# A change to a kernel

A Trainium2 kernel in raw Bass. Each change is traced through the code before it is run; then its result is given, and at the end why.

## The kernel

This version passes the check below. Parts that the changes do not touch are left out, as marked.

~~~python
import concourse.bass as bass
from concourse import mybir
from contextlib import ExitStack
P = 128
HD = 16
BLOCK = 16
VW = 32
CH = 512
PARTS = 3
Q_PARTS = (0, 0, 1, 1, 0, 2)
K_PARTS = (0, 1, 0, 1, 2, 0)
STACK = len(Q_PARTS) * HD
SHIFT_ROWS = 2
LO_SCALE = 2.0 ** 11
def adaln_block_kernel(nc, x_in, w_in, offs, amps, sharp, w_gate, w_up, w_down, c_in, wmod, out):
    fp32, bf16, fp16, i32 = mybir.dt.float32, mybir.dt.bfloat16, mybir.dt.float16, mybir.dt.int32
    ALU, ACT, AX = mybir.AluOpType, mybir.ActivationFunctionType, mybir.AxisListType
    B, L, D = x_in.shape
    H, KG = offs.shape
    FF = w_gate.shape[0]
    NT = L // P
    NC = L // CH
    TPC = CH // P
# ... lines 24 to 27 left out
    GW = G2 // P
# ... lines 29 to 41 left out
    with ctx:
        def sem(name):
            return ctx.enter_context(nc.semaphore(name))
        def held(stack):
            return lambda name, shape, dt: stack.enter_context(nc.sbuf_tensor(name, shape, dt))
        def psum(stack):
            return lambda name, shape, dt: stack.enter_context(nc.psum_tensor(name, shape, dt))
        START = 2
        ready = lambda i: i + START + 1
        free2 = lambda i: i + START - 1
        free1 = lambda i: i + START
        def chain(eng, done, base):
            count = [0]
            def link(ins):
                count[0] += 1
                ins.then_inc(done, 1)
                eng.wait_ge(done, base + count[0])
                return count[0]
            return link
# ... lines 61 to 66 stand in the diff
        ln_tmp = keep("ln_tmp", [P, 5, T], fp32)
        rstd = keep("rstd", [P, T], fp32)
        nmr = keep("nmr", [P, T], fp32)
        wguT = keep("wguT", [P, FC, 2 * FF], fp32)
        wdT = keep("wdT", [P, FT, D], fp32)
        def ln_statistics(dve, link, s_var, s_sqrt, turn):
# ... lines 73 to 79 left out
            nc.vector.scalar_tensor_tensor(out=var, in0=sq, scalar=0.25, in1=m2,
                                           op0=ALU.mult, op1=ALU.add).then_inc(s_var, 1)
# ... lines 82 to 98 left out
        with ExitStack() as st:
# ... lines 100 to 109 left out
            s_xin = sem("s_xin")
            s_win = sem("s_win")
            s_small = sem("s_small")
            s_consts = sem("s_consts")
            s_pool1 = sem("s_pool1")
            s_dve1 = sem("s_dve1")
            s_silu = sem("s_silu")
            s_rep = sem("s_rep")
            s_modp = sem("s_modp")
            s_modr = sem("s_modr")
            s_grel = sem("s_grel")
            s_gexp = sem("s_gexp")
            s_gout = sem("s_gout")
            s_var = sem("s_var")
# ... lines 124 to 130 stand in the diff
            s_fte = sem("s_fte")
            s_fload = sem("s_fload")
            s_fq = sem("s_fq")
            with ExitStack() as st1:
                sb1, ps1 = held(st1), psum(st1)
                NG = H * KG
                rel_i = sb1("rel_i", [P, GW], i32)
                rel = sb1("rel", [P, GW], fp32)
                par = sb1("par", [P, 3, NG], fp32)
                bump = sb1("bump", [P, NG, GW], fp32)
                bump2 = sb1("bump2", [P, NG, GW], fp32)
# ... lines 142 to 147 stand in the diff
                    @block.sync
                    def _(sp):
                        with sp.Fori(0, B) as b:
                            for q in range(NC):
                                sp.dma_start(X[:, bass.ds(b * NT + q * TPC, TPC), :],
                                             x_in[bass.ds(b, 1), q * CH:(q + 1) * CH, :].rearrange(
                                                 "a (t p) d -> p (a t) d", p=P)).then_inc(s_xin, 16)
                    @block.scalar
                    def _(act):
                        act.dma_start(par[:, 0, :], offs.rearrange("h k -> (h k)").partition_broadcast(P)).then_inc(s_small, 16)
                        act.dma_start(par[:, 1, :], sharp.rearrange("h k -> (h k)").partition_broadcast(P)).then_inc(s_small, 16)
                        act.dma_start(par[:, 2, :], amps.rearrange("h k -> (h k)").partition_broadcast(P)).then_inc(s_small, 16)
                        with nc.allow_non_contiguous_dma(reason="1024 values of c"):
                            for f in range(FC):
                                act.dma_start(c_raw[:, f, :], c_in[:, f * P:(f + 1) * P].rearrange(
                                    "b p -> p b")).then_inc(s_small, 16)
                        act.dma_start(w_raw[:], w_in.rearrange("(t p) d -> p t d", p=P)).then_inc(s_win, 16)
                        act.dma_start(wmod_sb[:], wmod.rearrange("(f p) n -> p f n", p=P)).then_inc(s_win, 16)
                        act.wait_ge(s_small, (3 + FC) * 16)
                        nc.scalar.activation(c_act[:], c_raw[:], ACT.Silu).then_inc(s_silu, 1)
                        for t in range(3 * D // P):
                            act.wait_ge(s_wt, t + 1)
                            nc.scalar.copy(winT[:, :, t * P:(t + 1) * P], pt[t % 2][:, :, 0:P]).then_inc(s_wte, 1)
                        act.wait_ge(s_grel, 1)
                        nc.scalar.activation(bump2[:], bump[:], ACT.Exp).then_inc(s_gexp, 1)
                        act.wait_ge(s_var, 1)
                        nc.scalar.activation(ln_tmp[:, 1, :], ln_tmp[:, 4, :], ACT.Sqrt).then_inc(s_sqrt, 1)
                    @block.gpsimd
                    def _(pool):
                        nc.gpsimd.memset(ident[:], 0.0)
                        nc.gpsimd.memset(revid[:], 0.0)
                        nc.gpsimd.iota(rel_i[:], pattern=[[1, GW]], base=-(L - 1), channel_multiplier=GW).then_inc(s_pool1, 1)
                        pool.wait_ge(s_pool1, 1)
                        nc.gpsimd.affine_select(out=ident[:], in_=ident[:], compare_op=ALU.not_equal, fill=1.0,
                                                base=0, pattern=[[-1, P]], channel_multiplier=1)
                        nc.gpsimd.affine_select(out=revid[:], in_=revid[:], compare_op=ALU.not_equal, fill=1.0,
                                                base=-(P - 1), pattern=[[1, P]], channel_multiplier=1).then_inc(s_consts, 1)
                    @block.vector
                    def _(dve):
                        link = chain(dve, s_dve1, 0)
                        dve.wait_ge(s_silu, 1)
                        nc.vector.tensor_copy(c_rep[:], c_act[:].unsqueeze(3).broadcast_to((P, FC, B, P))).then_inc(s_rep, 1)
# ... lines 190 to 194 left out
                        wide = lambda k: par[:, k, :].unsqueeze(2).broadcast_to((P, NG, GW))
                        link(nc.vector.tensor_tensor(bump[:], wide(0), rel[:].unsqueeze(1).broadcast_to((P, NG, GW)), ALU.subtract))
                        link(nc.vector.tensor_tensor(bump2[:], bump[:], wide(1), ALU.mult))
                        nc.vector.tensor_tensor(bump[:], bump2[:], bump[:], ALU.mult).then_inc(s_grel, 1)
                        dve.wait_ge(s_gexp, 1)
                        link(nc.vector.tensor_tensor(bump[:], bump2[:], wide(2), ALU.mult))
# ... lines 201 to 207 stand in the diff
                                dve.wait_ge(s_modp, k + 1)
                                src, dst = pm[k % 2][:, 0, 0:D], mod_row[:, slot, b, :]
                                if fix == "as is":
                                    nc.vector.tensor_copy(dst, src).then_inc(s_modr, 1)
                                elif fix == "one more":
                                    nc.vector.tensor_scalar_add(dst, src, 1.0).then_inc(s_modr, 1)
                                else:
# ... lines 215 to 221 left out
                                    nc.vector.tensor_tensor(dst, sgn[:, 0:D], dst, ALU.mult).then_inc(s_modr, 1)
                                k += 1
                        for piece in range(2):
                            for f in range(FC):
                                dve.wait_ge(s_modp, k + 1)
                                src, dst = pm[k % 2][:, 0, 0:B], mod_col[:, piece, f, :]
                                nc.vector.tensor_scalar_add(dst, src, float(piece)).then_inc(s_modr, 1)
                                k += 1
                        dve.wait_ge(s_xin, 16 * B * NC)
# ... lines 231 to 235 left out
                        dve.wait_ge(s_modr, 4 * B + 2 * FC + T // 2)
                        ln_statistics(dve, link, s_var, s_sqrt, 1)
                    @block.tensor
                    def _(pe):
# ... lines 240 to 259 left out
                        for piece in range(2):
                            for fo in range(FC):
                                pe.wait_ge(s_modr, k - 1)
                                for f in range(FC):
                                    last = nc.tensor.matmul(pm[k % 2][:, 0, 0:B],
                                                            wmod_sb[:, f, piece * D + fo * P:piece * D + (fo + 1) * P],
                                                            c_act[:, f, :], start=(f == 0), stop=(f == FC - 1))
# ... lines 267 to 278 stand in the diff
                DN = 2 * FT * D
                f_raw = sb1("f_raw", [P, FR], fp32)
                f_q = sb1("f_q", [P, FR], fp32)
                f_xn = sb1("f_xn", [P, FR], fp32)
                f_tmp = sb1("f_tmp", [P, FR], fp32)
                f_max = sb1("f_max", [P, FR // BLOCK], fp32)
# ... lines 285 to 296 left out
                with nc.Block() as block:
                    @block.sync
                    def _(sp):
                        sp.wait_ge(s_fz, 1)
                        for which, w in enumerate((w_gate, w_up)):
                            at = which * FT * D
                            full = FT - 1 if FTAIL < P else FT
                            sp.dma_start(f_raw[:, at:at + full * D].rearrange("p (t d) -> p t d", d=D),
                                         w[0:full * P, :].rearrange("(t p) d -> p t d", p=P)).then_inc(s_fload, 16)
                            if FTAIL < P:
                                sp.dma_start(f_raw[0:FTAIL, at + full * D:at + FT * D], w[full * P:FF, :]).then_inc(s_fload, 16)
                        sp.dma_start(f_raw[:, DN:].rearrange("p (t d) -> p t d", d=FF),
                                     w_down.rearrange("(t p) d -> p t d", p=P)).then_inc(s_fload, 16)
                    @block.vector
                    def _(dve):
                        link = chain(dve, s_fdve, 0)
                        nc.vector.memset(f_raw[:], 0.0).then_inc(s_fz, 1)
                        dve.wait_ge(s_fload, 16 * (5 if FTAIL < P else 3))
                        quantise(link, f_raw[:], f_q[:], f_max[:], f_inv[:], f_xn[:], f_tmp[:])
                        dve.sem_inc(s_fq, 1)
                    @block.tensor
                    def _(pe):
                        pe.wait_ge(s_fq, 1)
                        for k, job in enumerate(jobs):
                            if k >= 2:
                                pe.wait_ge(s_fte, k - 1)
                            for f, (src, rows, cols, dst) in enumerate(job):
                                last = nc.tensor.transpose(pf[k % 2][0:cols, f, 0:rows], src, ident[0:rows, 0:rows])
                            last.then_inc(s_ft, 1)
                    @block.scalar
                    def _(act):
                        for k, job in enumerate(jobs):
                            act.wait_ge(s_ft, k + 1)
                            for f, (src, rows, cols, dst) in enumerate(job):
                                last = nc.scalar.copy(dst, pf[k % 2][0:cols, f, 0:rows])
                            last.then_inc(s_fte, 1)
            with ExitStack() as st1:
                sb1, ps1 = held(st1), psum(st1)
# ... lines 335 to 343 left out
                s_hn, s_tp, s_hT, s_v, s_vsb = (sem(n) for n in ("s_hn", "s_tp", "s_hT", "s_v", "s_vsb"))
                s_qk, s_hi, s_rest, s_mid, s_lo = (sem(n) for n in ("s_qk", "s_hi", "s_rest", "s_mid", "s_lo"))
                s_part = [sem(f"s_part{i}") for i in range(2)]
                s_vst = [sem(f"s_vst{i}") for i in range(2)]
                with nc.Block() as block:
                    @block.vector
                    def _(dve):
                        dve.sem_inc(s_rest, START)
                        with dve.Fori(0, B) as b:
                            for q in range(NC):
                                g, u = b * NC + q, q % 2
                                dve.wait_ge(s_tp, free2(g))
# ... lines 356 to 361 left out
                                for m in range(NU):
                                    i = g * NU + m
                                    dve.wait_ge(s_hi, i + 1)
                                    nc.vector.scalar_tensor_tensor(
                                        out=rest[:, m % 2, :], in0=pqk[m % 2][:, :], scalar=(HD ** -0.5 if m < FC else 1.0),
                                        in1=part[:, m % 2, 0, :], op0=ALU.mult, op1=ALU.subtract).then_inc(s_rest, 1)
# ... lines 368 to 371 left out
                    def _(pe):
                        pe.sem_inc(s_tp, START)
                        pe.sem_inc(s_v, START)
                        with pe.Fori(0, B) as b:
                            for q in range(NC):
                                g, u = b * NC + q, q % 2
                                pe.wait_ge(s_hn, g + 1)
                                pe.wait_ge(s_hT, free1(g))
# ... lines 380 to 386 left out
                                pe.wait_ge(s_hT, ready(g))
                                for m in range(NU):
                                    is_k = m >= FC
                                    col = (0 if is_k else 2 * D) + (m % FC) * P
                                    pe.wait_ge(s_rest, free2(g * NU + m))
# ... lines 392 to 395 left out
                                pe.wait_ge(s_vsb, free1(g))
# ... lines 397 to 402 left out
                    def _(act):
# ... lines 404 to 408 left out
                        with act.Fori(0, B) as b:
                            for q in range(NC):
                                g, u = b * NC + q, q % 2
                                act.wait_ge(s_tp, ready(g))
                                act.wait_ge(s_v, free2(g))
# ... lines 414 to 419 left out
                                for m in range(NU):
# ... lines 421 to 423 left out
                                    nc.scalar.mul(part[:, m % 2, 0, :], pqk[m % 2][:, :],
                                                  HD ** -0.5 if m < FC else 1.0).then_inc(s_hi, 1)
                                    act.wait_ge(s_rest, ready(i))
                                    nc.scalar.copy(part[:, m % 2, 1, :], rest[:, m % 2, :]).then_inc(s_mid, 1)
                                act.wait_ge(s_v, ready(g))
# ... lines 429 to 431 left out
                    def _(sp):
                        with sp.Fori(0, B) as b:
                            for q in range(NC):
                                g, u = b * NC + q, q % 2
                                rq = NC - 1 - q
                                for m in range(NU):
                                    scr, at = (q_scr, q) if m < FC else (k_scr, rq)
                                    sp.wait_ge(s_lo, g * NU + m + 1)
                                    f = m % FC
                                    sp.dma_start(scr[bass.ds(b, 1), :, f * P:(f + 1) * P, at * CH:(at + 1) * CH].rearrange(
                                        "a s p c -> p (a s) c"), part[:, m % 2, :, :]).then_inc(s_part[m % 2], 16)
                                sp.wait_ge(s_vsb, ready(g))
                                sp.dma_start(v_scr[bass.ds(b, 1), rq * TPC:(rq + 1) * TPC, :, :].rearrange(
                                    "a t p d -> p (a t) d"), vsb[:, u, :, :]).then_inc(s_vst[u], 16)
                        for i in range(2):
                            sp.wait_ge(s_part[i], 16 * (B * NC * (NU // 2) + 1))
                            sp.wait_ge(s_vst[i], 16 * (B * NC // 2 + 1))
        LEAD = 2
        QUAD = 4
# ... lines 451 to 456 stand in the diff
            max_tab = sb("max_tab", [P, TW], fp16)
            q_st = sb("q_st", [P, 2, L], bf16)
            k_st = sb("k_st", [P, 2, L], bf16)
            v_st = sb("v_st", [P, 2, NT, VW], fp32)
            probs = sb("probs", [P, 2 * QUAD, CH], fp32)
            accT = sb("accT", [P, 2, CH], fp32)
            half_out = sb("half_out", [P, 2, HW], bf16)
            half_max = sb("half_max", [P, 2, TPC, 2], fp32)
# ... lines 465 to 501 stand in the diff
                    pool.wait_ge(s_setup, 1)
                    nc.gpsimd.memset(v_st[:, :, :, HD:HD + 1], 1.0).then_inc(s_setup, 1)
                    pool.wait_ge(s_setup, 2)
                    nc.gpsimd.memset(k_st[STACK:STACK + SHIFT_ROWS, :, :], 1.0)
            with nc.Block() as block:
                @block.sync
                def _(sp):
                    def load_tables(h):
                        for part_no in range(2):
                            sp.dma_start(bias_tab[:, h % 2, part_no, :] if isinstance(h, int) else
                                         bias_tab[:, bass.ds(h % 2, 1), part_no, :].rearrange("p a y -> p (a y)"),
                                         bass.AP(g_scr, (part_no * H + h) * G2, [[1, P], [1, TW]])).then_inc(s_tab, 16)
                    def load_item(h, b, u):
                        for scr, rows, order in ((q_scr, q_st, Q_PARTS), (k_scr, k_st, K_PARTS)):
                            for blk, pt_no in enumerate(order):
                                sp.dma_start(rows[blk * HD:(blk + 1) * HD, u, :],
                                             scr[b, pt_no, bass.ds(h * HD, HD), :]).then_inc(s_stack[u], 16)
                        sp.dma_start(v_st[:, u, :, 0:HD], v_scr[b, :, :, bass.ds(h * HD, HD)].rearrange(
                            "t p d -> p t d")).then_inc(s_stack[u], 16)
                    def store_shift(i, pr, u, c):
                        sp.wait_ge(s_shT, ready(i))
                        for r in range(SHIFT_ROWS):
                            sp.dma_start(q_st[STACK + r:STACK + r + 1, u, c * CH:(c + 1) * CH].rearrange(
                                "a (t p) -> a t p", p=P), shiftT[r * TPC:(r + 1) * TPC, pr, :]).then_inc(s_shrow[pr], 16)
                    def head(h, last):
                        for b in range(B):
# ... lines 528 to 532 left out
                            if not (last and b + 2 >= B):
                                sp.wait_ge(s_log, ready((h * B + b + 1) * NC * NT - 1))
                                sp.wait_ge(s_pv, ready((h * B + b + 1) * NC * NQ - 1))
# ... lines 536 to 539 left out
                    for pr in range(2):
                        sp.sem_inc(s_shrow[pr], 16 * SHIFT_ROWS)
# ... lines 542 to 549 left out
                def _(pe):
                    def max_tile(i, u, c, k):
                        rows = q_st[0:STACK, u, c * CH + k * P:c * CH + (k + 1) * P]
                        for hf in range(2):
                            n = (i * TPC + k) * 2 + hf
                            pe.wait_ge(s_ttr, free2(n))
                            for x in range(HB):
                                at = hf * HW + x * CH
                                last = nc.tensor.matmul(p_max[:, hf, x * CH:(x + 1) * CH], rows,
                                                        k_st[0:STACK, u, at:at + CH], start=True, stop=True)
                            last.then_inc(s_mx, 1)
                    def max_loads(turn, u):
                        pe.wait_ge(s_stack[u], 16 * LOADS * (turn + 1))
# ... lines 563 to 584 stand in the diff
                        if j == 0:
                            pe.wait_ge(s_acc, free1(i))
                        for g in range(QUAD):
                            kt = j * QUAD + g
# ... lines 589 to 599 stand in the diff
                            n = np_ * 2 + u
                            hs = (np_ // (B // 2)) % 2
                            for c in range(NC):
                                i = n * NC + c
                                begins = kind == "first" and u == 0 and c == 0
                                more = kind != "last" or u * NC + c < 2 * NC - LEAD
                                follows = kind != "last" or u * NC + c < 2 * NC - 1
# ... lines 607 to 614 stand in the diff
                                        values_quad(i - 1, u if c else 1 - u, NQ - 1)
                                    if j == 1:
# ... lines 617 to 623 stand in the diff
                                        for k in range(j * TPQ, (j + 1) * TPQ):
                                            max_tile(i + LEAD, mu, mc, k)
                    for s in (s_mx, s_shp, s_log, s_pv, s_po):
                        pe.sem_inc(s, START)
                    max_loads(0, 0)
                    for k in range(TPC):
                        max_tile(0, 0, 0, k)
                    shift_rows(0, 0, True)
                    for k in range(TPC):
                        max_tile(1, 0, 1, k)
                    pair(0, "first")
                    with pe.Fori(1, N // 2 - 1) as np_:
# ... lines 636 to 642 stand in the diff
                        act.wait_ge(s_pv, free2(i * NQ + j))
                        for kt in range(j * QUAD, (j + 1) * QUAD):
                            act.wait_ge(s_log, ready(i * NT + kt))
# ... lines 646 to 652 stand in the diff
                            for c in range(NC):
                                i = (np_ * 2 + u) * NC + c
                                begins = kind == "first" and u == 0 and c == 0
                                for j in range(NQ):
                                    exp_quad(i, j)
                                    if j == 0 and not begins:
# ... lines 659 to 667 left out
                def _(dve):
                    def row_tiles(i, pr, c, ks):
                        for k in ks:
                            for hf in range(2):
                                n = (i * TPC + k) * 2 + hf
                                at = c * CH + k * P + hf * HW
                                dve.wait_ge(s_mx, ready(n))
                                dve.wait_ge(s_ttr, free2(n))
                                dve.sem_inc(s_turn, 1)
                                nc.vector.tensor_tensor_reduce(
                                    out=half_out[:, hf, :], in0=p_max[:, hf, :], in1=max_tab[:, at:at + HW], scale=1.0,
                                    scalar=-3.0e38, op0=ALU.add, op1=ALU.max,
                                    accum_out=half_max[:, pr, k, hf:hf + 1]).then_inc(s_ttr, 1)
                    def shift_parts(i, pr, base):
                        link = chain(dve, s_adve, base)
                        dve.wait_ge(s_ttr, ready((i + 1) * TPC * 2 - 1))
                        link(nc.vector.tensor_tensor(row_max[:, pr, :], half_max[:, pr, :, 0], half_max[:, pr, :, 1], ALU.max))
                        dve.wait_ge(s_shp, free2(i))
                        link(nc.vector.tensor_single_scalar(shift[:, pr, 0, :], row_max[:, pr, :], -1.0, ALU.mult))
                        nc.vector.scalar_tensor_tensor(out=shift[:, pr, 1, :], in0=row_max[:, pr, :], scalar=-1.0,
                                                       in1=shift[:, pr, 0, :], op0=ALU.mult, op1=ALU.subtract).then_inc(s_sh, 1)
                    def copy_shift(i, pr, turn):
# ... lines 690 to 702 stand in the diff
                        src = bias_tab[:, h % 2, 0, :] if isinstance(h, int) else bias_tab[:, bass.ds(h % 2, 1), 0, :].rearrange("p a y -> p (a y)")
                        nc.vector.tensor_copy(max_tab[:, :], src).then_inc(s_maxtab, 1)
                    def pair(np_, kind):
                        for u in range(2):
                            n = np_ * 2 + u
                            for c in range(NC):
                                i = n * NC + c
                                begins = kind == "first" and u == 0 and c == 0
                                more = kind != "last" or u * NC + c < 2 * NC - LEAD
                                follows = kind != "last" or u * NC + c < 2 * NC - 1
                                mc, ahead = (c + LEAD) % NC, (c + LEAD) // NC
                                if more and mc == 0:
                                    table(i + LEAD, (n + ahead) // B)
                                    dve.wait_ge(s_maxtab, n + ahead + 1)
                                for j in range(NQ):
# ... lines 718 to 724 stand in the diff
                                    shift_parts(i + LEAD, c % 2, 2 * (i + LEAD))
                    for s in (s_ttr, s_sh, s_on, s_shT):
                        dve.sem_inc(s, START)
                    table(0, 0)
                    dve.wait_ge(s_maxtab, 1)
                    for i in range(LEAD):
                        row_tiles(i, i % 2, i, range(TPC))
                        shift_parts(i, i % 2, 2 * i)
                        if i == 0:
                            copy_shift(0, 0, 0)
                    pair(0, "first")
# ... lines 736 to 742 stand in the diff
                    with pool.Fori(0, H) as h:
# ... lines 744 to 750 stand in the diff
                                rows = X[:, bass.ds(b * NT + c * TPC, TPC), bass.ds(h * HD, HD)]
                                nc.gpsimd.tensor_tensor(rows, rows, o_g[:, pr, :, :], ALU.add).then_inc(s_xup, 1)
        with ExitStack() as st:
            sb, ps = held(st), psum(st)
            h0 = sb("h0", [P, 2, D], fp32)
# ... lines 756 to 780 left out
            (s_h0, s_h1, s_h2, s_xq, s_xt, s_xqT, s_gu, s_gs, s_hh, s_hq, s_ht, s_hqT,
             s_dn, s_fo, s_fg, s_res, s_fdv, s_bns, s_var2, s_sqrt2, s_adv, s_bdv) = (sem(n) for n in names)
            s_out = [sem(f"s_out{i}") for i in range(2)]
            row = lambda ap: ap.rearrange("p a d -> p (a d)")
            with nc.Block() as block:
                @block.vector
                def _(dve):
                    with dve.Fori(0, T // 2) as t2:
                        for u in range(2):
                            last = nc.vector.bn_stats(row(ln_stat[:, bass.ds(t2 * 2 + u, 1), :]), row(X[:, bass.ds(t2 * 2 + u, 1), :]))
                        last.then_inc(s_bns, 1)
                    dve.wait_ge(s_bns, T // 2)
                    ln_statistics(dve, chain(dve, s_fdv, 0), s_var2, s_sqrt2, 1)
                @block.scalar
                def _(act):
                    act.wait_ge(s_var2, 1)
                    nc.scalar.activation(ln_tmp[:, 1, :], ln_tmp[:, 4, :], ACT.Sqrt).then_inc(s_sqrt2, 1)
# ... lines 798 to 806 left out
            with nc.Block() as block:
                @block.scalar
                def _(act):
                    def turn(t, u, has):
                        if has(2):
                            act.wait_ge(s_h1, free2(t + 2))
                            nc.scalar.activation(h0[:, u, :], row(X[:, bass.ds(t + 2, 1), :]), ACT.Identity,
                                                 bias=nmr[:, bass.ds(t + 2, 1)], scale=rstd[:, bass.ds(t + 2, 1)]).then_inc(s_h0, 1)
                        if has(0):
                            act.wait_ge(s_gu, ready(t))
                            act.wait_ge(s_hh, free2(t))
                            nc.scalar.activation(gs[:, u], p_gu[:, 0:2, 0:HALF], ACT.Silu).then_inc(s_gs, 1)
                        if has(1):
                            act.wait_ge(s_xt, ready(t + 1))
                            act.wait_ge(s_gu, free2(t + 1))
                            nc.scalar.copy(xqT[:, 1 - u], p_xt[:, 0:D].rearrange("p (f c) -> p f c", f=FC)).then_inc(s_xqT, 1)
                        if has(-1):
                            v = 1 - u
                            act.wait_ge(s_ht, ready(t - 1))
                            act.wait_ge(s_dn, free2(t - 1))
# ... lines 827 to 830 left out
                            act.wait_ge(s_dn, ready(t - 1))
                            act.wait_ge(s_fg, free2(t - 1))
# ... lines 833 to 837 left out
                def _(pool):
                    def turn(t, u, has):
                        if has(2):
                            b = (t + 2) // NT
                            pool.wait_ge(s_h0, ready(t + 2))
                            nc.gpsimd.tensor_tensor(h1[:, u, :], h0[:, u, :], row(mod_row[:, CB, bass.ds(b, 1), :]), ALU.mult).then_inc(s_h1, 1)
                            pool.wait_ge(s_h1, ready(t + 2))
                            pool.wait_ge(s_xq, free2(t + 2))
                            nc.gpsimd.tensor_tensor(h2[:, u, :], h1[:, u, :], row(mod_row[:, SB, bass.ds(b, 1), :]), ALU.add).then_inc(s_h2, 1)
                        if has(-1):
                            v, b = 1 - u, (t - 1) // NT
                            pool.wait_ge(s_fo, ready(t - 1))
                            nc.gpsimd.tensor_tensor(fg[:, v, :], fo[:, v, :], row(mod_row[:, GB, bass.ds(b, 1), :]), ALU.mult).then_inc(s_fg, 1)
                            pool.wait_ge(s_fg, ready(t - 1))
                            pool.wait_ge(s_out[v], 16 * ((t - 1) // 2 + 1))
                            nc.gpsimd.tensor_tensor(res[:, v, :], fg[:, v, :], row(X[:, bass.ds(t - 1, 1), :]), ALU.add).then_inc(s_res, 1)
                    for s in (s_h1, s_h2, s_fg, s_res):
                        pool.sem_inc(s, START)
                    for v in range(2):
                        pool.sem_inc(s_out[v], 16)
                    tiles(pool, turn)
                @block.vector
                def _(dve):
# ... lines 861 to 881 left out
                def _(pe):
# ... lines 883 to 917 left out
                def _(sp):
                    with sp.Fori(0, B) as b:
                        for k in range(NT):
                            sp.wait_ge(s_res, ready(b * NT + k))
                            sp.dma_start(out[bass.ds(b, 1), k * P:(k + 1) * P, :].rearrange("a p d -> (a p) d"),
                                         res[:, k % 2, :]).then_inc(s_out[k % 2], 16)
                    for v in range(2):
                        sp.wait_ge(s_out[v], 16 * (T // 2 + 1))
# ... lines 926 to 943 left out
~~~

## The check

Each version is built for the chip and then run in the instruction-level simulator with its race detector on. The run must end, and the outputs must be finite and agree with the reference within bounds. A version can fail by a data race, a semaphore race, a deadlock, NaN or inf, wrong values, a read of memory that it has not written, or a refusal by the build. The simulator fills memory that was never written with NaN and refuses most reads of bytes that still belong to an earlier tile.

## Change 1, to the kernel above

~~~diff
--- before.py
+++ after.py
@@ -61,6 +61,7 @@
         keep = held(ctx)
         X = keep("X", [P, T, D], fp32)
         ident = keep("ident", [P, P], fp32)
+        live = keep("live", [1, H * NC], i32)
         mod_row = keep("mod_row", [P, 4, B, D], fp32)
         GA, SB, CB, GB = range(4)
         ln_stat = keep("ln_stat", [P, T, 6], fp32)
@@ -124,7 +125,7 @@
             s_sqrt = sem("s_sqrt")
             s_wt = sem("s_wt")
             s_wte = sem("s_wte")
-            s_gst = sem("s_gst")
+            s_gst, s_gmt, s_gmd, s_gm = (sem(n) for n in ("s_gst", "s_gmt", "s_gmd", "s_gm"))
             s_fz = sem("s_fz")
             s_fdve = sem("s_fdve")
             s_ft = sem("s_ft")
@@ -142,6 +143,12 @@
                 gval = sb1("gval", [P, H, GW], fp32)
                 glo = sb1("glo", [P, H, GW], fp32)
                 gpart = sb1("gpart", [P, 2, H, GW], fp16)
+                g_abs = sb1("g_abs", [P, H], fp32)
+                g_row = sb1("g_row", [H, P], fp32)
+                g_win = sb1("g_win", [H, NC, NT], fp32)
+                g_bit = sb1("g_bit", [H, NT], fp32)
+                g_word = sb1("g_word", [H, NC], fp32)
+                g_live = sb1("g_live", [H, NC], i32)
                 pm = [ps1(f"pm{i}", [P, 2, CH], fp32) for i in range(2)]
                 pt = [ps1(f"pt{i}", [P, 2, CH], fp32) for i in range(2)]
                 with nc.Block() as block:
@@ -201,7 +208,9 @@
                         link(nc.vector.tensor_reduce(gval[:], bump[:].rearrange("p (h k) w -> p h w k", k=KG), AX.X, ALU.add))
                         link(nc.vector.tensor_copy(gpart[:, 0], gval[:]))
                         link(nc.vector.tensor_tensor(glo[:], gval[:], gpart[:, 0], ALU.subtract))
-                        nc.vector.tensor_single_scalar(gpart[:, 1], glo[:], LO_SCALE, ALU.mult).then_inc(s_gout, 1)
+                        link(nc.vector.tensor_single_scalar(gpart[:, 1], glo[:], LO_SCALE, ALU.mult))
+                        nc.vector.tensor_reduce(g_abs[:], gpart[:].rearrange("p a h w -> p h a w"), AX.XY, ALU.max,
+                                                apply_absolute_value=True).then_inc(s_gout, 1)
                         k = 0
                         for b in range(B):
                             for slot, (piece, fix) in enumerate(((2, "gain"), (3, "as is"), (4, "one more"), (5, "gain"))):
@@ -267,12 +276,32 @@
                                 last.then_inc(s_modp, 1)
                                 k += 1
                 with nc.Block() as block:
+                    @block.tensor
+                    def _(pe):
+                        nc.tensor.transpose(pt[0][0:H, 0, 0:P], g_abs[:], ident[:]).then_inc(s_gmt, 1)
+                    @block.vector
+                    def _(dve):
+                        link = chain(dve, s_gmd, 0)
+                        for kt in range(NT):
+                            nc.vector.memset(g_bit[:, kt:kt + 1], float(2 ** kt))
+                        dve.wait_ge(s_gmt, 1)
+                        link(nc.vector.tensor_copy(g_row[:], pt[0][0:H, 0, 0:P]))
+                        for c in range(NC):
+                            window = bass.AP(g_row, c * CH // GW, [[P, H], [P // GW, NT], [1, (P + CH) // GW]])
+                            last = nc.vector.tensor_reduce(g_win[:, c, :], window, AX.X, ALU.max)
+                        link(last)
+                        link(nc.vector.tensor_single_scalar(g_win[:], g_win[:], 0.0, ALU.is_gt))
+                        link(nc.vector.tensor_tensor(g_win[:], g_win[:], g_bit[:].unsqueeze(1).broadcast_to((H, NC, NT)), ALU.mult))
+                        link(nc.vector.tensor_reduce(g_word[:], g_win[:], AX.X, ALU.add))
+                        nc.vector.tensor_copy(g_live[:], g_word[:]).then_inc(s_gm, 1)
+                with nc.Block() as block:
                     @block.sync
                     def _(sp):
                         for part in range(2):
                             sp.dma_start(g_scr[part].rearrange("h (p w) -> p h w", w=GW),
                                          gpart[:, part]).then_inc(s_gst, 16)
-                        sp.wait_ge(s_gst, 32)
+                        sp.dma_start(live[:].rearrange("a (h c) -> a h c", c=NC), g_live[:]).then_inc(s_gst, 16)
+                        sp.wait_ge(s_gst, 48)
             with ExitStack() as st1:
                 sb1, ps1 = held(st1), psum(st1)
                 FR = 2 * FT * D + FC * FF
@@ -451,6 +480,7 @@
         NQ = NT // QUAD
         TPQ = TPC // NQ if TPC >= NQ else 1
         STEPS = N * NC
+        OT = TPC // 2
         with ExitStack() as st:
             sb, ps = held(st), psum(st)
             bias_tab = sb("bias_tab", [P, 2, 2, TW], fp16)
@@ -465,37 +495,33 @@
             row_max = sb("row_max", [P, 2, TPC], fp32)
             shift = sb("shift", [P, 2, SHIFT_ROWS, TPC], bf16)
             shiftT = sb("shiftT", [SHIFT_ROWS * TPC, 2, P], bf16)
-            den = sb("den", [P, 2, TPC], fp32)
+            den = sb("den", [P, 2, OT], fp32)
+            o_sum = sb("o_sum", [P, 2, OT, HD + 1], fp32)
             o_n = sb("o_n", [P, 2, TPC, HD], fp32)
             o_g = sb("o_g", [P, 2, TPC, HD], fp32)
             ident_bf = sb("ident_bf", [P, P], bf16)
             ident16 = sb("ident16", [P, 2, P], fp16)
-            fold = sb("fold", [P, VW], fp32)
             p_max = ps("p_max", [P, 2, HW], fp32)
             p_log = [ps(f"p_log{i}", [P, CH], fp32) for i in range(2)]
             p_acc = ps("p_acc", [P, CH], fp32)
             p_misc = ps("p_misc", [P, CH], fp32)
-            p_out = p_misc[:, 0:TPC * VW].rearrange("p (t w) -> p t w", w=VW)
+            p_out = p_misc[:, 0:OT * P].rearrange("p (t g w) -> p t g w", g=QUAD, w=VW)
             p_sh = p_misc[0:SHIFT_ROWS * TPC, CH // 2:CH // 2 + P // 2].bitcast(bf16)
-            s_setup, s_setdve = sem("s_setup"), sem("s_setdve")
+            s_setup = sem("s_setup")
             s_tab = sem("s_tab")
             s_stack = [sem(f"s_stack{i}") for i in range(2)]
             s_mx, s_ttr, s_sh, s_shp, s_shT = (sem(n) for n in ("s_mx", "s_ttr", "s_sh", "s_shp", "s_shT"))
             s_shrow = [sem(f"s_shrow{i}") for i in range(2)]
-            s_adve, s_den, s_maxtab, s_turn = sem("s_adve"), sem("s_den"), sem("s_maxtab"), sem("s_turn")
+            s_adve, s_den, s_maxtab, s_turn, s_norm = (sem(n) for n in ("s_adve", "s_den", "s_maxtab", "s_turn", "s_norm"))
             s_log, s_exp, s_pv, s_acc, s_po, s_on, s_xg, s_xup = (
                 sem(n) for n in ("s_log", "s_exp", "s_pv", "s_acc", "s_po", "s_on", "s_xg", "s_xup"))
             LOADS = len(Q_PARTS) + len(K_PARTS) + 1
             with nc.Block() as block:
                 @block.vector
                 def _(dve):
-                    link = chain(dve, s_setdve, 0)
                     nc.vector.tensor_copy(ident_bf[:], ident[:])
                     nc.vector.tensor_copy(ident16[:, 0], ident[:])
                     nc.vector.tensor_single_scalar(ident16[:, 1], ident[:], 1.0 / LO_SCALE, ALU.mult)
-                    link(nc.vector.tensor_tensor(fold[:], ident[:, 0:VW], ident[:, VW:2 * VW], ALU.add))
-                    link(nc.vector.tensor_tensor(fold[:], fold[:], ident[:, 2 * VW:3 * VW], ALU.add))
-                    link(nc.vector.tensor_tensor(fold[:], fold[:], ident[:, 3 * VW:4 * VW], ALU.add))
                 @block.gpsimd
                 def _(pool):
                     nc.gpsimd.memset(v_st[:, :, :, HD:], 0.0).then_inc(s_setup, 1)
@@ -563,22 +589,26 @@
                     def shift_rows(i, pr, begins):
                         pe.wait_ge(s_sh, ready(i))
                         if not begins:
-                            pe.wait_ge(s_on, free1(i - 2))
+                            pe.wait_ge(s_on, ready(2 * (i - 2) - 1))
                         pe.wait_ge(s_shT, free1(i))
                         nc.tensor.transpose(p_sh, shift[:, pr, :, :].rearrange(
                             "p r t -> p (r t)"), ident_bf[:]).then_inc(s_shp, 1)
-                    def logits_quad(i, u, c, j, hs):
+                    def logits_quad(i, u, c, j, hs, word):
                         for kt in range(j * QUAD, (j + 1) * QUAD):
                             n = i * NT + kt
                             bank = p_log[kt % 2][:, :]
+                            keys = k_st[0:STACK + SHIFT_ROWS, u, kt * P:(kt + 1) * P]
+                            queries = q_st[0:STACK + SHIFT_ROWS, u, c * CH:(c + 1) * CH]
+                            y = kt * P + c * CH
                             pe.wait_ge(s_exp, free2(n))
-                            nc.tensor.matmul(bank, k_st[0:STACK + SHIFT_ROWS, u, kt * P:(kt + 1) * P],
-                                             q_st[0:STACK + SHIFT_ROWS, u, c * CH:(c + 1) * CH], start=True, stop=False)
-                            y = kt * P + c * CH
-                            for part_no in range(2):
-                                tab = bias_tab[:, bass.ds(hs, 1), part_no, y:y + CH].rearrange("p a y -> p (a y)")
-                                last = nc.tensor.matmul(bank, ident16[:, part_no], tab, start=False, stop=part_no == 1)
-                            last.then_inc(s_log, 1)
+                            with pe.If((word >> kt) & 1):
+                                nc.tensor.matmul(bank, keys, queries, start=True, stop=False)
+                                for part_no in range(2):
+                                    tab = bias_tab[:, bass.ds(hs, 1), part_no, y:y + CH].rearrange("p a y -> p (a y)")
+                                    last = nc.tensor.matmul(bank, ident16[:, part_no], tab, start=False, stop=part_no == 1)
+                                last.then_inc(s_log, 1)
+                            with pe.Else():
+                                nc.tensor.matmul(bank, keys, queries, start=True, stop=True).then_inc(s_log, 1)
                     def values_quad(i, u, j):
                         n = i * NQ + j
                         pe.wait_ge(s_exp, ready(n * QUAD + QUAD - 1))
@@ -589,11 +619,12 @@
                             last = nc.tensor.matmul(p_acc[g * VW:(g + 1) * VW, :], v_st[:, u, kt, :], probs[:, kt % (2 * QUAD), :],
                                                     start=(j == 0), stop=(j == NQ - 1), tile_position=(0, g * VW))
                         last.then_inc(s_pv, 1)
-                    def out_rows(i, pr):
+                    def out_rows(i, pr, r):
                         pe.wait_ge(s_acc, ready(i))
-                        pe.wait_ge(s_on, free1(i))
-                        for k in range(TPC):
-                            last = nc.tensor.matmul(p_out[:, k, :], accT[:, pr, k * P:(k + 1) * P], fold[:], start=True, stop=True)
+                        pe.wait_ge(s_on, free1(2 * i + r))
+                        for k in range(OT):
+                            t = r * OT + k
+                            last = nc.tensor.transpose(p_misc[:, k * P:(k + 1) * P], accT[:, pr, t * P:(t + 1) * P], ident[:])
                         last.then_inc(s_po, 1)
                     def pair(np_, kind):
                         for u in range(2):
@@ -607,8 +638,9 @@
                                 mc, ahead = (c + LEAD) % NC, (c + LEAD) // NC
                                 mu = (u + ahead) % 2
                                 pe.wait_ge(s_shrow[c % 2], 16 * SHIFT_ROWS * (n * (NC // 2) + c // 2 + 2))
+                                word = pe.value_load(live[0:1, bass.ds((np_ // (B // 2)) * NC + c, 1)], min_val=0, max_val=2 ** NT - 1)
                                 for j in range(NQ):
-                                    logits_quad(i, u, c, j, hs)
+                                    logits_quad(i, u, c, j, hs, word)
                                     if j > 0:
                                         values_quad(i, u, j - 1)
                                     elif not begins:
@@ -617,7 +649,9 @@
                                         if follows:
                                             shift_rows(i + 1, (c + 1) % 2, begins)
                                         if not begins:
-                                            out_rows(i - 1, (c + 1) % 2)
+                                            out_rows(i - 1, (c + 1) % 2, 0)
+                                    if j == 2 and not begins:
+                                        out_rows(i - 1, (c + 1) % 2, 1)
                                     if more:
                                         if j == 0 and mc == 0:
                                             max_loads(np_ + (u + ahead) // 2, mu)
@@ -636,7 +670,8 @@
                         pair(np_, "middle")
                     pair(N // 2 - 1, "last")
                     values_quad(STEPS - 1, 1, NQ - 1)
-                    out_rows(STEPS - 1, (NC - 1) % 2)
+                    for r in range(2):
+                        out_rows(STEPS - 1, (NC - 1) % 2, r)
                 @block.scalar
                 def _(act):
                     def exp_quad(i, j):
@@ -646,7 +681,7 @@
                             nc.scalar.activation(probs[:, kt % (2 * QUAD), :], p_log[kt % 2][:, :], ACT.Exp).then_inc(s_exp, 1)
                     def copy_acc(i, pr):
                         act.wait_ge(s_pv, ready(i * NQ + NQ - 1))
-                        act.wait_ge(s_po, free2(i))
+                        act.wait_ge(s_po, free2(2 * i - 1))
                         nc.scalar.copy(accT[:, pr, :], p_acc[:, :]).then_inc(s_acc, 1)
                     def pair(np_, kind):
                         for u in range(2):
@@ -690,13 +725,18 @@
                         dve.wait_ge(s_shp, ready(i))
                         dve.wait_ge(s_shrow[pr], 16 * SHIFT_ROWS * (turn + 1))
                         nc.vector.tensor_copy(shiftT[:, pr, :], p_sh).then_inc(s_shT, 1)
-                    def normalise(i, pr):
-                        dve.wait_ge(s_po, ready(i))
-                        dve.wait_ge(s_xup, free2(i))
-                        nc.vector.reciprocal(den[:, pr, :], p_out[:, :, HD]).then_inc(s_den, 1)
-                        dve.wait_ge(s_den, i + 1)
-                        nc.vector.tensor_tensor(o_n[:, pr, :, :], p_out[:, :, 0:HD],
-                                                den[:, pr, :].unsqueeze(2).broadcast_to((P, TPC, HD)), ALU.mult).then_inc(s_on, 1)
+                    def normalise(i, pr, r):
+                        n = 2 * i + r
+                        dve.wait_ge(s_po, ready(n))
+                        if r == 0:
+                            dve.wait_ge(s_xup, free2(i))
+                        nc.vector.tensor_reduce(o_sum[:, r], p_out[:, :, :, 0:HD + 1].rearrange("p t g w -> p t w g"),
+                                                AX.X, ALU.add).then_inc(s_on, 1)
+                        dve.wait_ge(s_on, ready(n))
+                        nc.vector.reciprocal(den[:, r, :], o_sum[:, r, :, HD]).then_inc(s_den, 1)
+                        dve.wait_ge(s_den, n + 1)
+                        nc.vector.tensor_tensor(o_n[:, pr, r * OT:(r + 1) * OT, :], o_sum[:, r, :, 0:HD],
+                                                den[:, r, :].unsqueeze(2).broadcast_to((P, OT, HD)), ALU.mult).then_inc(s_norm, 1)
                     def table(i, h):
                         dve.wait_ge(s_tab, 32 * (h + 1))
                         dve.wait_ge(s_ttr, i * TPC * 2 + START)
@@ -718,7 +758,9 @@
                                     if more:
                                         row_tiles(i + LEAD, c % 2, mc, range(j * TPQ, (j + 1) * TPQ))
                                     if j == 1 and not begins:
-                                        normalise(i - 1, (c + 1) % 2)
+                                        normalise(i - 1, (c + 1) % 2, 0)
+                                    if j == 2 and not begins:
+                                        normalise(i - 1, (c + 1) % 2, 1)
                                     if j == 1 and follows:
                                         copy_shift(i + 1, (c + 1) % 2, n * (NC // 2) + (c + 1) // 2)
                                 if more:
@@ -736,7 +778,8 @@
                     with dve.Fori(1, N // 2 - 1) as np_:
                         pair(np_, "middle")
                     pair(N // 2 - 1, "last")
-                    normalise(STEPS - 1, (NC - 1) % 2)
+                    for r in range(2):
+                        normalise(STEPS - 1, (NC - 1) % 2, r)
                 @block.gpsimd
                 def _(pool):
                     pool.sem_inc(s_xup, START)
@@ -744,7 +787,7 @@
                         with pool.Fori(0, B) as b:
                             for c in range(NC):
                                 i, pr = (h * B + b) * NC + c, c % 2
-                                pool.wait_ge(s_on, ready(i))
+                                pool.wait_ge(s_norm, 2 * (i + 1))
                                 gate = mod_row[:, GA, bass.ds(b, 1), bass.ds(h * HD, HD)].broadcast_to((P, TPC, HD))
                                 nc.gpsimd.tensor_tensor(o_g[:, pr, :, :], o_n[:, pr, :, :], gate, ALU.mult).then_inc(s_xg, 1)
                                 pool.wait_ge(s_xg, i + 1)
~~~

### Trace

**Step 1. The diff by hunk.**
- `live` [1, H*NC] i32 is kept for the whole kernel.
- Semaphores `s_gmt`, `s_gmd`, `s_gm` are added.
- Tiles `g_abs`, `g_row`, `g_win`, `g_bit`, `g_word`, `g_live` join the first scope.
- Write of `gpart[:, 1]` becomes linked, and a reduce into `g_abs` takes over `s_gout`.
- A new block transposes `g_abs` into `pt[0]` and builds the bit words. The store block adds a DMA to `live`, and its wait goes from 32 to 48.
- `OT = TPC // 2` is 2, as TPC is 4. `den` shrinks, `o_sum` is new, `fold` and `s_setdve` go. `p_out` covers columns 0..255 of `p_misc`; `p_sh` stays at 256..319.
- `shift_rows` waits on a new `s_on` count. `logits_quad` branches on a word.
- `out_rows` and `normalise` are split into halves r = 0, 1 at j = 1 and j = 2, with new counts on `s_po`, `s_on`, `s_norm`.
- `copy_acc` and the Pool wait follow the new counts.

**Step 2. Sizes.** Is there a j = 2? `NQ = NT // QUAD`, and the shape of `x_in`, which fixes L, is not printed. `p_max` takes 2·HW fp32 beside four other banks, so at most four banks, HW at most 1024. Taking HW = L/2 (its defining line is left out), L = 2048 fits: NT 16, NC 4, NQ 4, TPQ 1. At L = 1024 NQ would be 2 and r = 1 would never be issued inside `pair`. The loop `for x in range(HB)` points to more than one 512-column piece, so L = 2048 is taken below.

**Step 3. The window.** With G2 = 2L = 4096 (inferred from the table indices; left out), GW = 32. The AP on `g_row` has partition step P, exactly its row, as the Trainium skill demands of an SBUF operand. Start is 16c, step 4, length 20. The largest index is 48 + 60 + 19 = 127, inside the row of 128. For (kt, c) the table matmul reads indices kt·128 + c·512 up to 638 further, which is 20 groups of 32. The window covers precisely that, and a zero maximum of both absolute parts means the skipped products are zero.

**Step 4. Order in the new block.** Do the `g_bit` memsets reach their reader? They precede the linked copy into `g_row` on the same engine; the multiply comes three links later. The NC reduces into `g_win` end with `link(last)`. Word sums reach 65535, exact in fp32. `g_abs` is written in the preceding block. `pt[0]` gets H rows, and the copy waits `s_gmt` ≥ 1. These accesses close.

**Step 5. `live`.** Three DMAs of 16 give 48, and `sp.wait_ge(s_gst, 48)` needs all three in full. The [H, NC] source against a [1, H, NC] destination has the same form as `store_shift`. `value_load` reads index `(np_ // (B // 2)) * NC + c`, whose head equals that behind `hs`. Whether `pe.If` takes this integer expression is builder behaviour not shown.

**Step 6. The branch.** Both arms increment `s_log` once. The live arm runs start, middle, stop; the other starts and stops in one matmul. Each group resets its bank's bits, so counts and accumulation hold.

**Step 7. Half outputs, values.** The transpose gives `p_misc[p, k*128 + part]`, part = g·32 + w, which matches `p_out`. The reduce over g does the former fold; column HD is the sum of probabilities. `accT` is filled on all 128 partitions by four column groups, with zeros after HD in `v_st`. The reduce has one PSUM input. Values agree.

**Step 8. Counts.** Take i = 5.
- `copy_acc(5)` waits `s_po` ≥ free2(9) = 10, eight halves, through out_rows(3, 1): the last reader of that `accT` slot.
- Pool waits `s_norm` ≥ 12 for i = 5, both halves.
- `normalise(5, 0)` waits `s_xup` ≥ 6, four updates, through item 3, the last reader of the `o_n` slot.
- At the end, out_rows(STEPS-1, 1) waits for the reduce of r = 0, which DVE issues without needing r = 1. No cycle appears.

**Step 9. Bank `p_misc`.** `p_out` and `p_sh` share one 2 KiB bank, and `p_sh` sits in partitions 0..7, quadrant 0, which the transposes also write. The Trainium skill's PSUM page says a TensorE write and a VectorE read in one bank and quadrant collide even at disjoint columns, and that guarding goes by bank. So every PE write there must be ordered with every DVE read.

Middle step i = 5. PE at j = 1: `shift_rows(6)`, then `out_rows(4, 0)`; at j = 2: `out_rows(4, 1)`. DVE at j = 1: `normalise(4, 0)`, then `copy_shift(6)`; at j = 2: `normalise(4, 1)`.

- `shift_rows(6)` waits `s_on` ≥ ready(7) = 10, eight reduces, through normalise(3, 1). It also waits `s_shT` ≥ 8, copies 0..5. Ordered.
- `out_rows(4, 0)` waits `s_on` ≥ 10. `copy_shift(6)` follows normalise(4, 0), which waits `s_po` ≥ 11, hence that write. Ordered.
- `out_rows(4, 1)` waits `s_acc` and `s_on` ≥ free1(9) = 11. The eleventh comes from `tensor_reduce(o_sum[:, r] ...).then_inc(s_on, 1)` of normalise(4, 0). After that reduce DVE still has the reciprocal, the multiply, and `nc.vector.tensor_copy(shiftT[:, pr, :], p_sh)`.

So does anything hold `out_rows(4, 1)` until that copy has read `p_sh`?

**Step 10. Searching for an indirect edge.** PE between the two halves:
- max_tile(7, k = 1) waits `s_ttr` for tile k = 0, done by DVE at j = 0, before the copy.
- `logits_quad` j = 2 waits `s_exp`; ACT's exps wait `s_log` and `s_pv`, both from PE.
- `values_quad(5, 1)` waits `s_exp`, and the printed `out_rows` waits only `s_acc` and `s_on`.
- `s_shrow`, which follows the copy through `s_shT`, is next awaited at step 6; `s_shT` itself at the next `shift_rows`.

None of the lines printed for `values_quad` and `exp_quad` carries the copy's completion to PE. In the former arrangement one `out_rows` per step came before the copy, through `s_po`; the added half at j = 2 lies after it on PE with no such edge.

The same bytes are not touched: columns 0..255 against 256..319. The conflict is of bank and quadrant only. In time the copy probably runs earlier, since PE still has a quad of logits to do, but `s_shrow` and the DVE queue can delay it.

**Step 11. Remaining.** `o_sum[:, r]` and `den[:, r]` are reused after two halves on DVE, whose waits on the following half's `s_on` and `s_den` lie between. Removing `fold` removes its only user and its chain. Growth in SBUF is small.

**Step 12. Weighing.** Values, counts and liveness hold given L = 2048. The open place is the second `out_rows` against `copy_shift(i + 1)` in `p_misc`, met first at i = 1. A detector that judges PSUM by bank would report it; one that looks only at bytes or at actual overlap might let it by. The forecast is a data race of the bank kind, with some chance of a pass.

Verdict before the run: it fails with a data race (chance of passing: 42 in 100).

### Result

The version failed with a data race.

~~~text
PsumBankConflict: PSUM bank conflict (core 0): PE WRITE(p_misc) and the earlier DVE READ(p_misc) both use PSUM bank 7, partitions 0-31, and nothing orders them: the earlier instruction is DVE instruction #447 and engine PE is only synchronized with DVE instructions through #444.
Prior Instruction I-19839 : DVE TensorCopy wait:S[s_shrow0]>=64 out=[dt.bfloat16@shiftT_set:[[256, 8], [1, 128]]] in=[dt.bfloat16@p_misc_set+512:[[1024, 8], [1, 128]]]  update:S[s_shT]++1
Current Instruction I-4376 :  PE Matmult wait:S[s_on]>=3 out=[dt.float32@p_misc_set:[[512, 128], [1, 128]]] in=[dt.float32@ident_set:[[128, 128], [1, 128]], dt.float32@accT_set+256:[[1024, 128], [1, 128]]] start_tensor_calc=True stop_tensor_calc=True is_transpose=True tile_size=(128, 128) tile_position=(0, 0) 
~~~

## Trying a fix

Steps 9 and 10 found it. PE's `s_on` >= 3 is free1(1), `out_rows(0, 1, 1)`; DVE #447, waiting `s_shrow0` >= 64, is `copy_shift(2, 0, 1)`, past PE's knowledge at #444. Moving the copy before `normalise` would expose half 0, so PE needs a wait on `s_shT`.

~~~diff
--- before.py
+++ after.py
@@ -652,4 +652,6 @@
                                             out_rows(i - 1, (c + 1) % 2, 0)
                                     if j == 2 and not begins:
+                                        if follows:
+                                            pe.wait_ge(s_shT, ready(i + 1))
                                         out_rows(i - 1, (c + 1) % 2, 1)
                                     if more:
~~~

At i = 1 PE waits `s_shT` >= ready(2) = 5: START plus copies 0, 1 and 2. The copy needs only work PE issued by j = 1, so no cycle should form. The next `shift_rows(i + 2)` already waits the same count. In the final step `follows` is false, and `s_on` covers the last copy. A fault hidden behind the first stop, in the branch or the loop, is the main risk. Chance of passing: 85 in 100.

The patched version passed the check.

The run confirms that the wait on `s_shT` closes the conflict and that no cycle or hidden fault shows; the patched version was not run on a chip. It cures the fault: the second half now starts only after the copy has read `p_sh`, and the PE work queued behind it waits as well.

`out_rows(0, 1, 1)` should read `out_rows(0, 0, 1)`: `(c + 1) % 2` is 0 at c = 1. "The copy needs only work PE issued by j = 1" omits the `s_shrow` stores and Pool's `s_xup`.

## Why change 1 failed

The rule goes by bank and quadrant, not by column, as the Trainium skill's PSUM page states.

In the passing kernel the single `out_rows` of a step was answered by `normalise` before the copy. The next one, a step later, came after PE's wait on `s_shrow`, whose stores wait `s_shT`.

On a chip (not run) an overlap in time would raise PSUM_COLLISION and may give wrong data, by the same page.

The trace in hindsight. Steps 9 and 10 decided it, and both hold. Step 12 named the first meeting at i = 1, where the message puts it.

The failing run settles step 12's doubt whether the detector judges by bank: it does, and column-disjoint accesses are reported. It also shows that no line of `values_quad` or `exp_quad` gives PE the missing edge.

Step 2 rested on a left-out line for L = 2048; bank 7 for `p_misc` and a transpose at j = 2 agree with it. The patched version's pass shows no second fault in what steps 3 to 8 and 11 examined, the integer expression given to `pe.If` included, which step 5 left open.

To carry over. When a producer's turn in a PSUM bank is split in two, check the added access against every other engine's accesses to that bank and quadrant, reads and writes, disjoint columns included, and find for each the wait that orders the two, in either direction.
